# A change to a kernel

A Trainium2 kernel in raw Bass. Each change is traced through the code before it is run; then its result is given, and at the end why.

## The inputs

From the reference program:

~~~python
kernel_name = 'mk_recurrent_d1_jaxref_r4_8e75fa'
~~~

The reference program's inputs, by name, type and shape:

~~~text
L0_attn_x: float32 [8, 1024, 256]
L0_attn_Wq: float32 [256, 256]
L0_attn_Wk: float32 [256, 256]
L0_attn_Wv: float32 [256, 256]
L0_attn_Wo: float32 [256, 256]
L0_attn_rel_emb: float32 [32, 16]
L0_ffn_router_weight: float32 [8, 256]
L0_ffn_gate_up_proj: float32 [8, 512, 256]
L0_ffn_down_proj: float32 [8, 256, 256]
~~~

## The kernel

This version passes the check below. Parts that the changes do not touch are left out, as marked.

~~~python
from contextlib import ExitStack
import concourse.bass as bass
from concourse import mybir
F32 = mybir.dt.float32
BF16 = mybir.dt.bfloat16
I32 = mybir.dt.int32
U32 = mybir.dt.uint32
ALU = mybir.AluOpType
ACT = mybir.ActivationFunctionType
AX = mybir.AxisListType
P = 128
B, S, D = 8, 1024, 256
H, HD = 16, 16
G = 4
NG = H // G
T = S // P
NT = B * T
KD = D // P
E, F = 8, 256
NU = B * NG
EPS = 1e-5
BIG = 1.0e30
LOWEST = -3.0e38
NBUCKET = 32
NREL = 2 * P + P
QCAP = B * S
NX = 2 * B * S // P + E
DUMMY = E * QCAP
NROW = DUMMY + E * P
QTERM = (0, 0, 0, 1, 1, 2)
KTERM = (0, 1, 2, 0, 1, 0)
NTERM = len(QTERM)
KROWS = NTERM * HD
MROWS = 3
def phase_a(nc, x, cst, xs, xT_dram, slots_dram, dl_dram, fvec_dram, frow_dram, tab, unused):
    with ExitStack() as ctx:
        def sb(name, shape, dt=F32):
            return ctx.enter_context(nc.sbuf_tensor("a_" + name, shape, dt))
        def sem(name):
            return ctx.enter_context(nc.semaphore("a_" + name))
        ps = ctx.enter_context(nc.psum_tensor("a_ps", [P, 8, 512], F32))
# ... lines 42 to 117 left out
        CST = 16 * 7
# ... lines 119 to 125 left out
            def load(blk, j):
                sp.dma_start(xb[:, j], x[bass.ds(blk * S, S), :].rearrange("(t p) d -> p t d", p=P)
                             ).then_inc(x_loaded[j], 16)
            def store(blk, j):
                sp.wait_ge(xT_ready, blk * 4 + 4)
                sp.dma_start(xT_dram[bass.ds(blk, 1)].rearrange("o p k s -> (o p) k s"),
                             xT[:, j]).then_inc(xT_stored[j], 16)
                sp.wait_ge(slot_ready, blk + 1)
                sp.dma_start(slots_dram[bass.ds(blk, 1)].rearrange("o p s -> (o p) s"),
                             slot[:, j]).then_inc(slot_stored[j], 16)
                sp.dma_start(dl_dram[bass.ds(blk, 1)].rearrange("o p s -> (o p) s"),
                             dl[:, j]).then_inc(slot_stored[j], 16)
# ... lines 138 to 166 left out
            def scatter(blk, j):
                pool.wait_ge(xn_ready, blk * T + T)
                pool.wait_ge(slot_ready, blk + 1)
                pool.sem_inc(ppassed, 1)
                for c in range(2):
                    for t in range(T):
                        nc.gpsimd.indirect_dma_start(
                            xs[:, :], bass.IndirectOffsetOnAxis(ap=slot[:, j, c * T + t:c * T + t + 1], axis=0),
                            xn[:, j, t, :], None).then_inc(scattered[j], 16)
# ... lines 176 to 188 left out
        def _(act):
            def block_(i, j):
                blk = i * 2 + j
                act.wait_ge(var_ready, blk + 1)
                nc.scalar.activation(sd[:], var[:], ACT.Sqrt).then_inc(sd_ready, 1)
                if not isinstance(i, int):
                    act.wait_ge(xT_stored[j], i * 16)
                for c in range(4):
                    act.wait_ge(xnT_psum, blk * 4 + c + 1)
                    nc.scalar.copy(xT[:, j, :, c * 256:(c + 1) * 256],
                                   ps[:, c % 2, :].rearrange("p (k s) -> p k s", k=KD)
                                   ).then_inc(xT_ready, 1)
# ... lines 201 to 206 left out
        def _(v):
            n = [0]
            V = nc.vector
            def seq(ins):
                ins.then_inc(dve, 1)
                n[0] += 1
                v.wait_ge(dve, base[0] + n[0])
                return ins
# ... lines 215 to 222 left out
            def block_(i, j):
# ... lines 224 to 241 left out
                seq(V.tensor_tensor(rstd[:], r0[:], r3[:], ALU.mult))
                if not isinstance(i, int):
                    v.wait_ge(scattered[j], i * (16 * 2 * T))
                    v.wait_ge(xnT_psum, blk * 4 - 4)
# ... lines 246 to 264 left out
                for t in range(T):
                    ins = V.tensor_tensor(acum[:, t + 1, :], acum[:, t, :], both[:, t, :], ALU.add)
                    if t < T - 1:
                        seq(ins)
                    else:
                        ins.then_inc(acum_ready, 1)
                v.wait_ge(pos_psum, blk + 1)
# ... lines 272 to 275 left out
                seq(V.tensor_copy(acum[:, 0, :], acum[:, T, :]))
                if not isinstance(i, int):
                    v.wait_ge(slot_stored[j], i * 32)
                for c in range(2):
# ... lines 280 to 288 left out
            with v.Fori(1, B // 2) as i:
                n[0] = 0
                base[0] = i * per + start
                for j in range(2):
                    block_(i, j)
            assert n[0] == per
            n[0] = 0
            base[0] = start + per * (B // 2)
# ... lines 297 to 325 left out
        def _(pe):
            M = nc.tensor
# ... lines 328 to 331 left out
            def block_(i, j):
                blk = i * 2 + j
                past = not isinstance(blk, int) or blk >= 1
                for c in range(4):
                    pe.wait_ge(xn_ready, blk * T + 2 * c + 2)
# ... lines 337 to 366 left out
def phase_b(nc, cst, xs, ys, tab):
    U = 4
    with ExitStack() as ctx:
        def sb(name, shape, dt=F32):
            return ctx.enter_context(nc.sbuf_tensor("b_" + name, shape, dt))
        def sem(name):
            return ctx.enter_context(nc.semaphore("b_" + name))
        ps = ctx.enter_context(nc.psum_tensor("b_ps", [P, 8, 512], F32))
# ... lines 375 to 398 left out
        def fixed(t):
            return isinstance(t, int)
        def loop(eng, body):
            for j in range(U):
                body(0, j)
            with eng.Fori(1, NX // U - 1) as i:
                for j in range(U):
                    body(i, j)
            for j in range(U):
                body(NX // U - 1, j)
        block = ctx.enter_context(nc.Block())
        @block.sync
        def _(sp):
            sp.dma_start(ident[:], cst["ident"]).then_inc(w_loaded, 16)
            sp.dma_start(wgu[:], cst["wgu"]).then_inc(w_loaded, 16)
            sp.dma_start(wd[:], cst["wd"]).then_inc(w_loaded, 16)
            def body(i, j):
                t = i * U + j
                if not fixed(t) or t >= U:
                    sp.wait_ge(xT_psum, t - U + 1)
                row = nc.sync.value_load(tab[0:1, 0, bass.ds(t, 1)], min_val=0, max_val=NROW - P)
                sp.dma_start(xt[:, j, :], xs[bass.ds(row, P), :]).then_inc(x_loaded[j], 16)
            loop(sp, body)
        @block.gpsimd
        def _(pool):
            def body(i, j):
                t = i * U + j
                pool.wait_ge(y_ready, t + 1)
                pool.dma_start(ys[bass.ds(t * P, P), :], y[:, j % 2, :]).then_inc(y_stored[j % 2], 16)
            loop(pool, body)
            for n in range(2):
                pool.wait_ge(y_stored[n], 16 * (NX // 2))
        @block.tensor
        def _(pe):
            M = nc.tensor
            pe.wait_ge(w_loaded, 48)
            def transpose_x(i, jj):
                t, j = i * U + jj, jj % U
                pe.wait_ge(x_loaded[j], (i + jj // U) * 16 + 16)
                if not fixed(t) or t >= 2:
                    pe.wait_ge(xT_ready, t - 1)
                for k in range(KD):
                    ins = M.transpose(xt_ps[:, j % 2, k * P:(k + 1) * P], xt[:, j, k * P:(k + 1) * P], ident[:])
                ins.then_inc(xT_psum, 1)
            def gate_up(t, j, e):
                pe.wait_ge(xT_ready, t + 1)
                if not fixed(t) or t >= 2:
                    pe.wait_ge(h_ready, t - 1)
                for k in range(KD):
                    ins = M.matmul(gu_ps[:, j % 2, :], xT[:, j % 2, k, :],
                                   wgu[:, bass.ds(e, 1), k, :].rearrange("p o n -> p (o n)"),
                                   start=(k == 0), stop=(k == KD - 1))
                ins.then_inc(gu_psum, 1)
            def transpose_h(t, j):
                pe.wait_ge(h_ready, t + 1)
                if not fixed(t) or t >= 2:
                    pe.wait_ge(hT_ready, t - 1)
                for k in range(KD):
                    ins = M.transpose(ht_ps[:, j % 2, k * P:(k + 1) * P], h[:, j % 2, k * P:(k + 1) * P], ident[:])
                ins.then_inc(hT_psum, 1)
            def down(t, j, e):
                pe.wait_ge(hT_ready, t + 1)
                if not fixed(t) or t >= 2:
                    pe.wait_ge(y_ready, t - 1)
                for k in range(KD):
                    ins = M.matmul(y_ps[:, j % 2, 0:D], hT[:, j % 2, k, :],
                                   wd[:, bass.ds(e, 1), k, :].rearrange("p o n -> p (o n)"),
                                   start=(k == 0), stop=(k == KD - 1))
                ins.then_inc(y_psum, 1)
            def expert(t):
                return nc.tensor.value_load(tab[0:1, 1, bass.ds(t, 1)], min_val=0, max_val=E - 1)
            def body(i, j):
                t = i * U + j
                if not fixed(t) or t < NX - 1:
                    transpose_x(i, j + 1)
                gate_up(t, j, expert(t))
                if not fixed(t) or t >= 1:
                    transpose_h(t - 1, (j - 1) % U)
                if not fixed(t) or t >= 2:
                    down(t - 2, (j - 2) % U, expert(t - 2))
            transpose_x(0, 0)
# ... lines 480 to 484 left out
        def _(act):
            def copy_x(t, j):
                act.wait_ge(xT_psum, t + 1)
                if not fixed(t) or t >= 2:
                    act.wait_ge(gu_psum, t - 1)
                nc.scalar.copy(xT[:, j % 2].rearrange("p k s -> p (k s)"),
                               xt_ps[:, j % 2, 0:D]).then_inc(xT_ready, 1)
            def tanh(t, j):
                act.wait_ge(gu_psum, t + 1)
                if not fixed(t) or t >= 2:
                    act.wait_ge(ga_ready, t - 1)
                nc.scalar.activation(th[:, j % 2, :], gu_ps[:, j % 2, 0:F], ACT.Tanh,
                                     scale=0.5).then_inc(th_ready, 1)
            def copy_h(t, j):
                act.wait_ge(hT_psum, t + 1)
                if not fixed(t) or t >= 2:
                    act.wait_ge(y_psum, t - 1)
                nc.scalar.copy(hT[:, j % 2].rearrange("p k s -> p (k s)"),
                               ht_ps[:, j % 2, 0:F]).then_inc(hT_ready, 1)
            def body(i, j):
                t = i * U + j
                if not fixed(t) or t < NX - 1:
                    copy_x(t + 1, (j + 1) % U)
                tanh(t, j)
                if not fixed(t) or t >= 1:
                    copy_h(t - 1, (j - 1) % U)
            copy_x(0, 0)
# ... lines 512 to 514 left out
        def _(v):
            V = nc.vector
            def swiglu(t, j):
                v.wait_ge(th_ready, t + 1)
                V.scalar_tensor_tensor(out=ga[:, j % 2, :], in0=th[:, j % 2, :], scalar=1.0,
                                       in1=gu_ps[:, j % 2, 0:F], op0=ALU.add, op1=ALU.mult).then_inc(ga_ready, 1)
                v.wait_ge(ga_ready, t + 1)
                if not fixed(t) or t >= 2:
                    v.wait_ge(hT_psum, t - 1)
                V.tensor_tensor(h[:, j % 2, :], gu_ps[:, j % 2, F:2 * F], ga[:, j % 2, :],
                                ALU.mult).then_inc(h_ready, 1)
            def copy_y(i, jj):
                t, j = i * U + jj, jj % U
                v.wait_ge(y_psum, t + 1)
                if not fixed(t) or t >= 2:
                    v.wait_ge(y_stored[j % 2], (i * (U // 2) + jj // 2) * 16)
                V.tensor_copy(y[:, j % 2, :], y_ps[:, j % 2, 0:D]).then_inc(y_ready, 1)
            def body(i, j):
                t = i * U + j
                swiglu(t, j)
                if not fixed(t) or t >= 2:
                    copy_y(i, j - 2)
            loop(v, body)
            copy_y(NX // U, -2)
            copy_y(NX // U, -1)
def phase_c(nc, cst, xT_dram, frow_dram, part_dram, ctx_dram):
    with ExitStack() as ctx:
        def sb(name, shape, dt=F32):
            return ctx.enter_context(nc.sbuf_tensor("c_" + name, shape, dt))
        def sem(name):
            return ctx.enter_context(nc.semaphore("c_" + name))
        ps = ctx.enter_context(nc.psum_tensor("c_ps", [P, 8, 512], F32))
        NS = 3
        st_ps = [ps[:, n, :] for n in range(NS)]
        o_ps = ps[:, 3:5].rearrange("p b n -> p (b n)")
        NR = 3
        ring = [ps[:, 5 + n, :] for n in range(NR)]
        PS = 2 * G
        ident = sb("ident", [P, P])
        wqkv = sb("wqkv", [P, KD, NG, 3 * G * HD])
        cos = sb("cos", [P, T, 2 * G * HD])
        sin = sb("sin", [P, T, 2 * G * HD])
        bias = sb("bias", [P, H, 2 * P])
        biasT = sb("biasT", [P, H, 2 * P])
        xT = sb("xT", [P, KD, S])
        qst = sb("qst", [P, NG, G, S], BF16)
        kst = sb("kst", [P, NG, G, S], BF16)
        vst = sb("vst", [P, NG, T, G, 2 * HD])
        qkf = sb("qkf", [P, T, 2 * G * HD])
        ra = sb("ra", [P, T // 2, 2 * G * HD])
        rb = sb("rb", [P, T // 2, 2 * G * HD])
        qk = sb("qk", [P, T, 2 * G * HD])
        part = [sb(f"part{n}", [P, S], BF16) for n in range(3)]
        rest = sb("rest", [P, S])
        mp = sb("mp", [P, G * T, 3])
        mx = sb("mx", [P, G * T])
        mpart = [sb(f"mpart{n}", [G * T, P], BF16) for n in range(3)]
        mr = sb("mr", [G * T, P])
        prob = sb("prob", [P, PS, S])
        oT = sb("oT", [P, S])
        rs = sb("rs", [P, T * G])
        cn = sb("cn", [P, 2, T, G * HD])
        w_loaded = sem("w_loaded")
        bias_loaded = sem("bias_loaded")
        kones = sem("kones")
        vones = sem("vones")
        mp_set = sem("mp_set")
        passed = sem("passed")
        x_loaded = sem("x_loaded")
        ring_full = sem("ring_full")
        qkf_ready = sem("qkf_ready")
        v_ready = sem("v_ready")
        rope_step = sem("rope_step")
        qk_ready = sem("qk_ready")
        p0_ready = sem("p0_ready")
        flat_ready = sem("flat_ready")
        rest_ready = sem("rest_ready")
        p1_ready = sem("p1_ready")
        p2_ready = sem("p2_ready")
        part_stored = sem("part_stored")
        stack_loaded = [sem(f"stack_loaded{n}") for n in range(2)]
        max_done = sem("max_done")
        mx_ready = sem("mx_ready")
        mr_ready = sem("mr_ready")
        m_ready = sem("m_ready")
        m_loaded = sem("m_loaded")
        st_full = sem("st_full")
        biased = sem("biased")
        exped = sem("exped")
        pv_done = sem("pv_done")
        oT_ready = sem("oT_ready")
        o_ready = sem("o_ready")
        rs_ready = sem("rs_ready")
        cn_ready = sem("cn_ready")
        cn_stored = [sem(f"cn_stored{n}") for n in range(2)]
        NW = 4
        NSTACK = 6
        def max_items():
            out = []
            for qt in range(T):
                last = (qt + 1) * P
                near = min(last, 512)
                per = 512 // near
                for h0 in range(0, G, per):
                    out.append(("near", qt, h0, per, last - near, near))
                far = last - near
                if far:
                    per = 512 // far if far <= 256 else 1
                    for h0 in range(0, G, per):
                        out.append(("far", qt, h0, per, 0, far))
            return out
        MAXI = max_items()
        NMAX = len(MAXI)
        PROJ = [("proj", p) for p in range(T // 2)]
        QKT = [("qkT", c) for c in range(2)]
        FULL = MAXI[:6] + PROJ + MAXI[6:22] + QKT + MAXI[22:] + [("mT",)]
        NI = len(FULL)
        assert NI % NR == 0 and len(PROJ + QKT) % NR == 0
        PIECES = [(kt, h, c, min(S - kt * P, c + 512))
                  for kt in range(T) for h in range(G) for c in range(0, S - kt * P, 512)]
        NP = len(PIECES)
        UPTO = [sum(1 for p in PIECES if p[0] <= kt) for kt in range(T)]
        assert NP % NS == 0
        def ring_items(with_max, with_proj):
            if with_max and with_proj:
                return FULL
            return MAXI + [("mT",)] if with_max else PROJ + QKT if with_proj else []
        LEAD = 7
        WEIGHT = 400
        def plan(u, with_max, with_proj):
            todo = ring_items(with_max, with_proj)
            early, filling = isinstance(u, int) and u <= 0, isinstance(u, int) and u < 0
            out, n, q = [], 0, 0
            def ring_item():
                nonlocal n
                it = todo[n]
                if it[0] == "mT" and not filling:
                    return
                out.append(("ring", n, it))
                n += 1
            while n < len(todo) and (filling or n < LEAD):
                ring_item()
                if n == 2 and not early:
                    out.append(("last",))
                if n == 5 and not early:
                    out.append(("back",))
                if n == LEAD and not early:
                    out.append(("norm",))
            if filling:
                return out + ([("p1", 0), ("p1", 1)] if with_proj else [])
            if not todo and not early:
                out += [("last",), ("back",), ("norm",)]
            total = sum(S - kt * P + WEIGHT for kt in range(T) for h in range(G))
            done = 0
            second = []
            for kt in range(T):
                for h in range(G):
                    for c in (p for p in PIECES if p[:2] == (kt, h)):
                        out.append(("piece", q, c))
                        q += 1
                    if h == 1 and kt:
                        out.append(("pv", kt - 1))
                    done += S - kt * P + WEIGHT
                    if second and kt * G + h >= second[0]:
                        out += [("p1", 0), ("p1", 1)]
                        second = []
                    at = n
                    while n < len(todo) - 1 and (n - LEAD + 1) * total * MAX_BY <= (len(todo) - 1 - LEAD) * done:
                        if todo[n] == QKT[1]:
                            second = [kt * G + h + 3]
                        ring_item()
                    if todo and at == n == len(todo) - 1 and kt * G + h >= MT_AT:
                        out.append(("ring", n, todo[n]))
                        n += 1
            assert n == len(todo) and q == NP and not second
            return out
        MAX_BY = 0.9
        MT_AT = 0
        def ring_no(u, r):
            return r if isinstance(u, int) and u == -2 else u * NI + (NI + len(PROJ + QKT) + r)
        def run(eng, body):
            body(-2, -1, NG - 2, False, True)
            body(-1, -1, NG - 1, True, True)
            for j in range(NG):
                body(j, 0, j, True, True)
            with eng.Fori(1, B - 1) as i:
                for j in range(NG):
                    body(i * NG + j, i, j, True, True)
            for j in range(NG):
                u = NU - NG + j
                body(u, B - 1, j, u < NU - 1, u < NU - 2)
        def later(u, n):
            return not isinstance(u, int) or u >= n
        block = ctx.enter_context(nc.Block())
        @block.sync
        def _(sp):
            def load_x(b):
                if later(b, 1):
                    sp.wait_ge(v_ready, b * NG * (T // 2))
                sp.dma_start(xT[:], xT_dram[bass.ds(b, 1)].rearrange("o p k s -> (o p) k s")
                             ).then_inc(x_loaded, 16)
            def load_stacks(u, j):
                for n, ready in enumerate((p0_ready, p1_ready, p2_ready)):
                    sp.wait_ge(ready, u * 2 + 2)
                    sp.dma_start(part_dram[n], part[n][:]).then_inc(part_stored, 16)
                sp.wait_ge(part_stored, u * 48 + 48)
                half = G * HD * S
                for stack, terms, at in ((qst, QTERM, 0), (kst, KTERM, half)):
                    t = 0
                    while t < NTERM:
                        step = terms[t + 1] - terms[t] if t + 1 < NTERM else 0
                        n = 1
                        while step >= 0 and t + n < NTERM and terms[t + n] - terms[t + n - 1] == step:
                            n += 1
                        src = bass.AP(tensor=part_dram.tensor, offset=terms[t] * 2 * half + at,
                                      ap=[[step * 2 * half, n], [G * S, HD], [1, G * S]])
                        sp.dma_start(stack[t * HD:(t + n) * HD, j % NG].rearrange("p h s -> p (h s)"),
                                     src).then_inc(stack_loaded[j % 2], 16)
                        t += n
            def load_m(u, j):
                sp.wait_ge(m_ready, u * 3 + 3)
                for n in range(3):
                    sp.dma_start(qst[KROWS + n:KROWS + n + 1, j % NG, :, :].rearrange("o h (q i) -> o (h q) i", i=P),
                                 mpart[n][:]).then_inc(m_loaded, 16)
            def store(u, j, b):
                sp.wait_ge(cn_ready, u + 1)
                sp.dma_start(ctx_dram[bass.ds(b * S, S), j * G * HD:(j + 1) * G * HD]
                             .rearrange("(t p) d -> p t d", p=P), cn[:, j % 2]).then_inc(cn_stored[j % 2], 16)
            load_x(0)
            for dst, name in ((wqkv, "wqkv"), (ident, "ident"), (cos, "cos"), (sin, "sin")):
                sp.dma_start(dst[:], cst[name]).then_inc(w_loaded, 16)
            def body(u, i, j, with_max, with_proj):
                if later(u, 1):
                    store(u - 1, (j - 1) % NG, i if j else i - 1)
                if with_proj:
                    if later(u, -1):
                        sp.wait_ge(stack_loaded[(j + 1) % 2], (i * 2 + (j + 1) // 2 + 1) * 16 * NSTACK)
                    load_stacks(u + 2, (j + 2) % NG)
                    if j == 1 and not (isinstance(i, int) and i == B - 1):
                        load_x(i + 1)
                if with_max:
                    load_m(u + 1, (j + 1) % NG)
            run(sp, body)
            store(NU - 1, NG - 1, B - 1)
            for n in range(2):
                sp.wait_ge(cn_stored[n], 16 * (NU // 2))
        @block.tensor
        def _(pe):
            M = nc.tensor
            def take(u, todo, r):
                k = 0
                if r < NR:
                    if isinstance(u, int) and u == -2:
                        return
                    todo = PROJ + QKT if isinstance(u, int) and u == -1 else FULL
                    r += len(todo)
                    k = -1
                it = todo[r - NR]
                if it[0] == "proj":
                    pe.wait_ge(v_ready, (u + (2 + k)) * (T // 2) + (it[1] + 1))
                elif it[0] == "qkT":
                    pe.wait_ge(flat_ready, (u + (2 + k)) * 2 + (it[1] + 1))
                elif it[0] == "mT":
                    pe.wait_ge(mr_ready, (u + (1 + k)) + 1)
                else:
                    pe.wait_ge(max_done, (u + (1 + k)) * NMAX + (MAXI.index(it) + 1))
            def proj(i, j, p, bank):
                if p == 0 and j % NG == 0:
                    pe.wait_ge(x_loaded, (i + j // NG) * 16 + 16)
                for t in range(2):
                    for k in range(KD):
                        ins = M.matmul(bank[:, t * 256:t * 256 + 3 * G * HD],
                                       xT[:, k, (2 * p + t) * P:(2 * p + t + 1) * P],
                                       wqkv[:, k, j % NG, :], start=(k == 0), stop=(k == KD - 1))
                ins.then_inc(ring_full, 1)
            def qkT(u, c, bank):
                pe.wait_ge(qk_ready, u * 2 + c + 1)
                for t in range(4):
                    ins = M.transpose(bank[:, t * P:(t + 1) * P], qk[:, 4 * c + t, :], ident[:])
                ins.then_inc(ring_full, 1)
            def maxi(u, i, j, it, bank):
                if it == MAXI[0]:
                    pe.wait_ge(stack_loaded[j % 2], (i * 2 + (j // 2 + 1)) * (16 * NSTACK))
                kind, qt, h0, per, k0, keys = it
                for h in range(h0, h0 + per):
                    c = (h - h0) * keys
                    ins = M.matmul(bank[:, c:c + keys], qst[0:KROWS, j % NG, h, qt * P:(qt + 1) * P],
                                   kst[0:KROWS, j % NG, h, k0:k0 + keys], start=True, stop=True)
                ins.then_inc(ring_full, 1)
            def mT(u, bank):
                pe.wait_ge(mx_ready, u + 1)
                M.transpose(bank[0:G * T, 0:P], mx[:], ident[:]).then_inc(ring_full, 1)
            def piece(u, j, q, kt, h, c, e):
                if q == 0:
                    pe.wait_ge(m_loaded, u * 48 + 48)
                if later(u, 1) or q >= NS:
                    pe.wait_ge(exped, u * NP + q - NS + 1)
                M.matmul(st_ps[q % NS][:, 0:e - c], kst[0:KROWS + MROWS, j, h, kt * P:(kt + 1) * P],
                         qst[0:KROWS + MROWS, j, h, kt * P + c:kt * P + e],
                         start=True, stop=True).then_inc(st_full, 1)
            def pv(u, g, kt):
                pe.wait_ge(exped, u * NP + UPTO[kt])
                if kt == 0 and later(u, 1):
                    pe.wait_ge(cn_ready, u)
                q0 = kt * P
                for c0, c1 in ((q0, 512), (max(q0, 512), S)):
                    if c0 >= c1:
                        continue
                    for h in range(G):
                        ins = M.matmul(o_ps[32 * h:32 * h + 32, c0:c1], vst[:, g, kt, h, :],
                                       prob[:, (kt * G + h) % PS, c0 - q0:c1 - q0],
                                       start=(kt == 0), stop=(kt == (3 if c1 == 512 else T - 1)))
                ins.then_inc(pv_done, 1)
            def back(u):
                pe.wait_ge(oT_ready, u + 1)
                for t in range(T):
                    ins = M.transpose(o_ps[:, t * P:(t + 1) * P], oT[:, t * P:(t + 1) * P], ident[:])
                ins.then_inc(o_ready, 1)
            def body(u, i, j, with_max, with_proj):
                todo = ring_items(with_max, with_proj)
                for st in plan(u, with_max, with_proj):
                    if st[0] == "piece":
                        piece(u, j, st[1], *st[2])
                    elif st[0] == "pv":
                        pv(u, j, st[1])
                    elif st[0] == "last":
                        pv(u - 1, (j - 1) % NG, T - 1)
                    elif st[0] == "back":
                        back(u - 1)
                    elif st[0] == "ring":
                        r, it = st[1:]
                        bank = ring[r % NR]
                        take(u, todo, r)
                        if it[0] == "proj":
                            proj(i, j + 2, it[1], bank)
                        elif it[0] == "qkT":
                            qkT(u + 2, it[1], bank)
                        elif it[0] == "mT":
                            mT(u + 1, bank)
                        else:
                            maxi(u + 1, i, j + 1, it, bank)
            pe.wait_ge(w_loaded, 16 * NW)
            pe.wait_ge(kones, 1)
            pe.wait_ge(vones, 2)
            run(pe, body)
            pv(NU - 1, NG - 1, T - 1)
            back(NU - 1)
        @block.vector
        def _(v):
            V = nc.vector
            V.memset(mp[:], LOWEST).then_inc(mp_set, 1)
            v.wait_ge(mp_set, 1)
            V.memset(kst[KROWS:KROWS + MROWS].rearrange("p a h s -> p (a h s)"), 1.0).then_inc(kones, 1)
            v.wait_ge(bias_loaded, 16 * 2 * H)
            def maxi(u, j, it, bank):
                kind, qt, h0, per, k0, keys = it
                bank = bank[:, 0:per * keys].rearrange("p (h k) -> p h k", h=per)
                out = mp[:].rearrange("p (h q) n -> p h q n", h=G)[:, h0:h0 + per, qt, :]
                if kind == "near":
                    wn = min(2 * P, keys)
                    if keys > wn:
                        V.tensor_reduce(out[:, :, 1], bank[:, :, 0:keys - wn], AX.X, ALU.max)
                    else:
                        v.sem_inc(passed, 1)
                    for h in range(per):
                        ins = V.tensor_tensor_reduce(
                            out=bank[:, h, keys - wn:keys], in0=bank[:, h, keys - wn:keys],
                            in1=biasT[:, (j % NG) * G + h0 + h, 2 * P - wn:2 * P],
                            scale=1.0, scalar=LOWEST, op0=ALU.add, op1=ALU.max,
                            accum_out=out[:, h, 0:1])
                else:
                    ins = V.tensor_reduce(out[:, :, 2], bank, AX.X, ALU.max)
                ins.then_inc(max_done, 1)
                if it == MAXI[-1]:
                    v.wait_ge(max_done, u * NMAX + NMAX)
                    V.tensor_reduce(mx[:], mp[:], AX.X, ALU.max).then_inc(mx_ready, 1)
            def mT(u, bank):
                if later(u, 1):
                    v.wait_ge(m_loaded, u * 48)
                src = bank[0:G * T, 0:P]
                V.tensor_scalar(mpart[0][:], src, -1.0, None, ALU.mult).then_inc(m_ready, 1)
                v.wait_ge(m_ready, u * 3 + 1)
                V.scalar_tensor_tensor(out=mr[:], in0=src, scalar=-1.0, in1=mpart[0][:], op0=ALU.mult,
                                       op1=ALU.subtract).then_inc(mr_ready, 1)
                v.wait_ge(mr_ready, u + 1)
                V.tensor_copy(mpart[1][:], mr[:]).then_inc(m_ready, 1)
                v.wait_ge(m_ready, u * 3 + 2)
                V.tensor_tensor(mpart[2][:], mr[:], mpart[1][:], ALU.subtract).then_inc(m_ready, 1)
            def add_bias(u, j, q, kt, h):
                v.wait_ge(st_full, u * NP + q + 1)
                w = min(2 * P, S - kt * P)
                V.tensor_tensor(st_ps[q % NS][:, 0:w], st_ps[q % NS][:, 0:w],
                                bias[:, j * G + h, 0:w], ALU.add).then_inc(biased, 1)
            def norm(u, i, jj):
                j = jj % NG
                v.wait_ge(o_ready, u + 1)
                heads = o_ps.rearrange("p (h z) -> p h z", z=2 * HD)
                V.reciprocal(rs[:], heads[:, :, HD]).then_inc(rs_ready, 1)
                v.wait_ge(rs_ready, u + 1)
                if later(u, 2):
                    v.wait_ge(cn_stored[j % 2], (i * 2 + jj // 2) * 16)
                V.tensor_tensor(cn[:, j % 2].rearrange("p t (h z) -> p (t h) z", z=HD), heads[:, :, 0:HD],
                                rs[:].unsqueeze(2).to_broadcast([P, T * G, HD]), ALU.mult).then_inc(cn_ready, 1)
            def body(u, i, j, with_max, with_proj):
                for st in plan(u, with_max, with_proj):
                    if st[0] == "piece" and st[2][2] == 0:
                        add_bias(u, j, st[1], *st[2][:2])
                    elif st[0] == "norm":
                        norm(u - 1, i, j - 1)
                    elif st[0] == "ring" and st[2][0] not in ("proj", "qkT"):
                        r, it = st[1:]
                        v.wait_ge(ring_full, ring_no(u, r) + 1)
                        if it[0] == "mT":
                            mT(u + 1, ring[r % NR])
                        else:
                            maxi(u + 1, j + 1, it, ring[r % NR])
            run(v, body)
            norm(NU - 1, B - 1, NG - 1)
        @block.scalar
        def _(act):
            for h in range(H):
                act.dma_start(biasT[:, h, :], bass.AP(tensor=frow_dram.tensor, offset=(h * P * 2 + 1) * NREL + P - 1,
                                                      ap=[[2 * NREL - 1, P], [1, 2 * P]])).then_inc(bias_loaded, 16)
            for h in range(H):
                act.dma_start(bias[:, h, :], bass.AP(tensor=frow_dram.tensor, offset=h * P * 2 * NREL + P - 1,
                                                     ap=[[2 * NREL - 1, P], [1, 2 * P]])).then_inc(bias_loaded, 16)
            act.wait_ge(vones, 2)
            def proj(u, j, p, bank):
                src = bank.rearrange("p (t c) -> p t c", t=2)
                w = 2 * G * HD
                at = slice(2 * p, 2 * p + 2)
                nc.scalar.copy(qkf[:, at, :], src[:, :, 0:w]).then_inc(qkf_ready, 1)
                nc.scalar.copy(vst[:, j % NG, at, :, 0:HD],
                               src[:, :, w:w + G * HD].rearrange("p t (h z) -> p t h z", z=HD)).then_inc(v_ready, 1)
            def qkT(u, c, bank):
                at = slice(c * 512, (c + 1) * 512)
                if later(u, 1) and c == 0:
                    act.wait_ge(part_stored, u * 48)
                nc.scalar.copy(part[0][:, at], bank).then_inc(p0_ready, 1)
                nc.scalar.copy(rest[:, at], bank).then_inc(flat_ready, 1)
            def second(u, c):
                act.wait_ge(rest_ready, u * 2 + c + 1)
                nc.scalar.copy(part[1][:, c * 512:(c + 1) * 512],
                               rest[:, c * 512:(c + 1) * 512]).then_inc(p1_ready, 1)
            def piece(u, q, kt, h, c, e):
                if h == 0 and c == 0 and (later(u, 1) or kt >= 2):
                    act.wait_ge(pv_done, u * T + (kt - 1))
                if c == 0:
                    act.wait_ge(biased, u * (T * G) + (kt * G + h + 1))
                else:
                    act.wait_ge(st_full, u * NP + q + 1)
                nc.scalar.activation(prob[:, (kt * G + h) % PS, c:e], st_ps[q % NS][:, 0:e - c],
                                     ACT.Exp).then_inc(exped, 1)
            def copy_o(u):
                act.wait_ge(pv_done, u * T + T)
                nc.scalar.copy(oT[:], o_ps).then_inc(oT_ready, 1)
            def body(u, i, j, with_max, with_proj):
                for st in plan(u, with_max, with_proj):
                    if st[0] == "piece":
                        piece(u, st[1], *st[2])
                    elif st[0] == "last":
                        copy_o(u - 1)
                    elif st[0] == "p1":
                        second(u + 2, st[1])
                    elif st[0] == "ring" and st[2][0] in ("proj", "qkT"):
                        r, it = st[1:]
                        act.wait_ge(ring_full, ring_no(u, r) + 1)
                        if it[0] == "proj":
                            proj(u + 2, j + 2, it[1], ring[r % NR])
                        else:
                            qkT(u + 2, it[1], ring[r % NR])
            run(act, body)
            copy_o(NU - 1)
        @block.gpsimd
        def _(pool):
            nc.gpsimd.memset(vst[:], 0.0).then_inc(vones, 1)
            pool.wait_ge(vones, 1)
            nc.gpsimd.memset(vst[:, :, :, :, HD:HD + 1], 1.0).then_inc(vones, 1)
            pool.wait_ge(w_loaded, 16 * NW)
            def unit(u):
                wh = G * HD // 2
                def halves(a):
                    return a.rearrange("p t (a z) -> p t a z", a=2)
                for c in range(2):
                    at = slice(4 * c, 4 * c + 4)
                    pool.wait_ge(qkf_ready, u * 4 + (2 * c + 2))
                    if later(u, 1) or c:
                        pool.wait_ge(qk_ready, u * 2 + c)
                    nc.gpsimd.tensor_tensor(ra[:], qkf[:, at, :], cos[:, at, :], ALU.mult).then_inc(rope_step, 1)
                    for o in range(2):
                        to, of = slice(o * wh, (o + 1) * wh), slice((1 - o) * wh, (2 - o) * wh)
                        nc.gpsimd.tensor_tensor(halves(rb[:])[:, :, :, to], halves(qkf[:, at, :])[:, :, :, of],
                                                halves(sin[:, at, :])[:, :, :, to], ALU.mult).then_inc(rope_step, 1)
                    pool.wait_ge(rope_step, u * 6 + (3 * c + 3))
                    nc.gpsimd.tensor_tensor(qk[:, at, :], ra[:], rb[:], ALU.add).then_inc(qk_ready, 1)
                for c in range(2):
                    at = slice(c * 512, (c + 1) * 512)
                    pool.wait_ge(flat_ready, u * 2 + (c + 1))
                    nc.gpsimd.tensor_tensor(rest[:, at], rest[:, at], part[0][:, at],
                                            ALU.subtract).then_inc(rest_ready, 1)
                for c in range(2):
                    at = slice(c * 512, (c + 1) * 512)
                    pool.wait_ge(p1_ready, u * 2 + (c + 1))
                    nc.gpsimd.tensor_tensor(part[2][:, at], rest[:, at], part[1][:, at],
                                            ALU.subtract).then_inc(p2_ready, 1)
            unit(0)
            with pool.Fori(1, NU) as u:
                unit(u)
def phase_d(nc, x, cst, ctx_dram, ys, slots_dram, dl_dram, unused, out):
    with ExitStack() as ctx:
        def sb(name, shape, dt=F32):
            return ctx.enter_context(nc.sbuf_tensor("d_" + name, shape, dt))
        def sem(name):
            return ctx.enter_context(nc.semaphore("d_" + name))
        ps = ctx.enter_context(nc.psum_tensor("d_ps", [P, 8, 512], F32))
        ident = sb("ident", [P, P])
        wo = sb("wo", [P, KD, D])
        slot = sb("slot", [P, B, 2 * T], U32)
        yf = sb("yf", [P, B, 2 * T])
        yg = sb("yg", [P, B, 2 * T])
        yi = sb("yi", [P, B, 2 * T], U32)
        dl = sb("dl", [P, B, T])
        ex = sb("ex", [P, B, T])
        den = sb("den", [P, B, T])
        w1 = sb("w1", [P, B, T])
        w2 = sb("w2", [P, B, T])
        cx = sb("cx", [P, 2, T, D])
        xr = sb("xr", [P, 2, T, D])
        y1 = sb("y1", [P, 2, T, D])
        y2 = sb("y2", [P, 2, T, D])
        cT = sb("cT", [P, 2, D])
        fa = sb("fa", [P, 2, D])
        fb = sb("fb", [P, 2, D])
        th = sb("th", [P, 2, D])
        fc = sb("fc", [P, 2, D])
        fd = sb("fd", [P, 2, D])
        ob = sb("ob", [P, 2, T, D])
        cst_loaded = sem("cst_loaded")
        w_ready = sem("w_ready")
        w_step = sem("w_step")
        y_step = sem("y_step")
        yi_ready = sem("yi_ready")
        c_loaded = [sem(f"c_loaded{n}") for n in range(2)]
        x_loaded = [sem(f"x_loaded{n}") for n in range(2)]
        y_loaded = [sem(f"y_loaded{n}") for n in range(2)]
        cT_psum = sem("cT_psum")
        cT_ready = sem("cT_ready")
        s_psum = sem("s_psum")
        fa_ready = sem("fa_ready")
        fb_ready = sem("fb_ready")
        th_ready = sem("th_ready")
        fc_ready = sem("fc_ready")
        fd_ready = sem("fd_ready")
        o_ready = sem("o_ready")
        o_stored = [sem(f"o_stored{n}") for n in range(2)]
        block = ctx.enter_context(nc.Block())
        def old(b, n):
            return not isinstance(b, int) or b >= n
        @block.sync
        def _(sp):
            sp.dma_start(ident[:], cst["ident"]).then_inc(cst_loaded, 16)
            sp.dma_start(wo[:], cst["wo"]).then_inc(cst_loaded, 16)
            sp.dma_start(slot[:], slots_dram.rearrange("b p s -> p b s")).then_inc(cst_loaded, 16)
            sp.dma_start(dl[:], dl_dram.rearrange("b p s -> p b s")).then_inc(cst_loaded, 16)
            for b in range(B):
                j = b % 2
                if b >= 2:
                    sp.wait_ge(cT_psum, (b - 1) * T)
                    sp.wait_ge(o_ready, (b - 1) * T)
                rows = slice(b * S, (b + 1) * S)
                sp.dma_start(cx[:, j], ctx_dram[rows, :].rearrange("(t p) d -> p t d", p=P)).then_inc(c_loaded[j], 16)
                sp.dma_start(xr[:, j], x[rows, :].rearrange("(t p) d -> p t d", p=P)).then_inc(x_loaded[j], 16)
                if b >= 1:
                    sp.wait_ge(o_ready, b * T)
                    sp.dma_start(out[(b - 1) * S:b * S, :].rearrange("(t p) d -> p t d", p=P),
                                 ob[:, 1 - j]).then_inc(o_stored[1 - j], 16)
            sp.wait_ge(o_ready, B * T)
            sp.dma_start(out[(B - 1) * S:B * S, :].rearrange("(t p) d -> p t d", p=P),
                         ob[:, (B - 1) % 2]).then_inc(o_stored[(B - 1) % 2], 16)
            for n in range(2):
                sp.wait_ge(o_stored[n], 16 * (B // 2))
        @block.gpsimd
        def _(pool):
            pool.wait_ge(yi_ready, 1)
            for b in range(B):
                if b >= 2:
                    pool.wait_ge(fb_ready, (b - 1) * T)
                for t in range(T):
                    for c, y in ((0, y1), (1, y2)):
                        nc.gpsimd.indirect_dma_start(
                            y[:, b % 2, t, :], None, ys[:, :],
                            bass.IndirectOffsetOnAxis(ap=yi[:, b, c * T + t:c * T + t + 1], axis=0)
                        ).then_inc(y_loaded[b % 2], 16)
        @block.tensor
        def _(pe):
            M = nc.tensor
            pe.wait_ge(cst_loaded, 64)
            def tile(i, b, t):
                pass
# ... lines 1114 to 1130 left out
        def _(act):
            act.wait_ge(cst_loaded, 64)
            nc.scalar.activation(ex[:], dl[:], ACT.Exp).then_inc(w_step, 1)
            for i in range(NT):
                act.wait_ge(cT_psum, i + 1)
                if i >= 2:
                    act.wait_ge(s_psum, i - 1)
                nc.scalar.copy(cT[:, i % 2, :], ps[:, i % 2, 0:D]).then_inc(cT_ready, 1)
                act.wait_ge(fb_ready, i + 1)
                if i >= 2:
                    act.wait_ge(fc_ready, i - 1)
                nc.scalar.activation(th[:, i % 2, :], fb[:, i % 2, :], ACT.Tanh, scale=0.5).then_inc(th_ready, 1)
        @block.vector
        def _(v):
            V = nc.vector
# ... lines 1146 to 1164 left out
            def mix(i):
                b, t = i // T, i % T
                if t == 0:
                    v.wait_ge(y_loaded[b % 2], 32 * T * (b // 2 + 1))
                    v.wait_ge(x_loaded[b % 2], 16 * (b // 2 + 1))
                V.tensor_scalar(fa[:, i % 2, :], y1[:, b % 2, t, :], w1[:, b, t:t + 1], None,
                                ALU.mult).then_inc(fa_ready, 1)
                v.wait_ge(fa_ready, i + 1)
                V.scalar_tensor_tensor(out=fb[:, i % 2, :], in0=y2[:, b % 2, t, :], scalar=w2[:, b, t:t + 1],
                                       in1=fa[:, i % 2, :], op0=ALU.mult, op1=ALU.add).then_inc(fb_ready, 1)
            def gate(i):
# ... lines 1176 to 1183 left out
                v.wait_ge(fd_ready, i + 1)
                if t == 0 and b >= 2:
                    v.wait_ge(o_stored[b % 2], 16 * (b // 2))
                V.scalar_tensor_tensor(out=ob[:, b % 2, t, :], in0=fd[:, i % 2, :], scalar=0.5,
# ... lines 1188 to 1193 left out
def build(nc, x, cst, out):
    xs = nc.dram_tensor("queue_x", [NROW, D], F32, kind="Internal").ap()
    ys = nc.dram_tensor("tiles_y", [NX * P, D], F32, kind="Internal").ap()
    xT_dram = nc.dram_tensor("xT", [B, P, KD, S], F32, kind="Internal").ap()
    slots_dram = nc.dram_tensor("slots", [B, P, 2 * T], U32, kind="Internal").ap()
    dl_dram = nc.dram_tensor("logit_diff", [B, P, T], F32, kind="Internal").ap()
    fvec_dram = nc.dram_tensor("bias_by_distance", [H, 2, NREL], F32, kind="Internal").ap()
    frow_dram = nc.dram_tensor("bias_rows", [H, P, 2, NREL], F32, kind="Internal").ap()
    part_dram = nc.dram_tensor("parts", [3, P, S], BF16, kind="Internal").ap()
    ctx_dram = nc.dram_tensor("context", [B * S, D], F32, kind="Internal").ap()
    with nc.sbuf_tensor("tile_table", [1, 2, NX], I32) as tab, nc.sbuf_tensor("unused", [P, E], F32) as unused:
# ... lines 1205 to 1218 left out
    def rope_table(t):
        q = np.repeat(t * scale, G, axis=1)
        k = np.repeat(t, G, axis=1)
        return np.ascontiguousarray(np.concatenate([q, k], 1).reshape(T, P, 2 * G * HD).transpose(1, 0, 2)).astype(f32)
# ... lines 1223 to 1245 left out
def kernel(L0_attn_x, L0_attn_Wq, L0_attn_Wk, L0_attn_Wv, L0_attn_Wo, L0_attn_rel_emb,
# ... lines 1247 to 1250 left out
    def rows(w):
        return np.ascontiguousarray(np.asarray(w).reshape(KD, P, -1).transpose(1, 0, 2))
# ... lines 1253 to 1269 left out
    aps = {n: nc.dram_tensor("in_" + n, a.shape, mybir.dt.from_np(a.dtype), kind="ExternalInput").ap()
           for n, a in data.items()}
    out = nc.dram_tensor("out", [B * S, D], F32, kind="ExternalOutput").ap()
# ... lines 1273 to 1276 left out
~~~

## The check

Each version is built for the chip and then run in the instruction-level simulator with its race detector on. The run must end, and the outputs must be finite and agree with the reference within bounds. A version can fail by a data race, a semaphore race, a deadlock, NaN or inf, wrong values, a read of memory that it has not written, or a refusal by the build. The simulator fills memory that was never written with NaN and refuses most reads of bytes that still belong to an earlier tile.

## Change 1, to the kernel above

~~~diff
--- before.py
+++ after.py
@@ -703,6 +703,17 @@
             for j in range(NG):
                 u = NU - NG + j
                 body(u, B - 1, j, u < NU - 1, u < NU - 2)
+        LAG = 2
+        def vector_order(plan):
+            queue = []
+            for st in plan:
+                if st[0] == "ring" and st[2][0] in ("near", "far"):
+                    queue.append(st)
+                    while len(queue) > (0 if st[2] == MAXI[-1] else LAG):
+                        yield queue.pop(0)
+                else:
+                    yield st
+            assert not queue
         def later(u, n):
             return not isinstance(u, int) or u >= n
         block = ctx.enter_context(nc.Block())
@@ -916,7 +927,7 @@
                 V.tensor_tensor(cn[:, j % 2].rearrange("p t (h z) -> p (t h) z", z=HD), heads[:, :, 0:HD],
                                 rs[:].unsqueeze(2).to_broadcast([P, T * G, HD]), ALU.mult).then_inc(cn_ready, 1)
             def body(u, i, j, with_max, with_proj):
-                for st in plan(u, with_max, with_proj):
+                for st in vector_order(plan(u, with_max, with_proj)):
                     if st[0] == "piece" and st[2][2] == 0:
                         add_bias(u, j, st[1], *st[2][:2])
                     elif st[0] == "norm":
~~~

### Trace

1. Hunk by hunk.
 Hunk 1 (after `run`): adds `LAG = 2` and the Python generator `vector_order(plan)`. It holds back "near"/"far" ring entries in a list and yields all other entries at once. It touches no buffer itself.
 Hunk 2 (vector `body`): `plan(...)` becomes `vector_order(plan(...))`. On the vector queue this moves the `maxi` reductions, which read ring banks 5 to 7, write `mp` and increment `max_done`, relative to `add_bias` (`st_ps` banks 0 to 2, `biased`), `norm` and `mT`. The PE and ACT orders stay as in `plan`, and SP's order is unchanged.

2. Names and build. The parameter `plan` shadows the function only inside the generator, and the call passes `plan(u, with_max, with_proj)`, which is a list. `MAXI` is defined above. `st[2]` is a tuple such as `("near", qt, h0, per, k0, keys)`, and `MAXI[-1]` is unique in the list. At `MAXI[-1]` the threshold is 0, so the queue drains and `assert not queue` holds. When `todo` is empty or only `PROJ + QKT`, nothing is queued. No operand or instruction is new. This closes.

3. Order among the maxima. The queue is first in, first out, so `max_done` counts the same items in the same order as PE's `MAXI.index(it) + 1`. The wait `v.wait_ge(ring_full, ring_no(u, r) + 1)` travels with its own `r`, so each delayed reduction still waits for its own bank to be filled. `mT` follows `MAXI[-1]` in `FULL`, after the drain. Data order closes here.

4. Bank reuse. May PE overwrite a bank that vector now reads later? `take` makes PE wait on `max_done` of `todo[r - NR]` before filling ring entry r, so a late read only makes PE later. There is no race. The question becomes whether PE can be made to wait for ever.

5. Sizes. The items of `max_items()` per qt are 1, 2, 4, 4, 4+1, 4+2, 4+4 and 4+4, so `NMAX` = 38. `FULL` has 38 + 4 + 2 + 1 = 45 entries, and 45 % 3 = 0, as the assert asks. Entries 0..5 are MAXI[0..5], 6..9 are the four projections, and 10 onward are MAXI[6..21].

6. What vector consumes, and when. With `LAG` 2, MAXI[k] is yielded when MAXI[k+2] enters the queue. Among consecutive maxima, entry r-3 is thus consumed on reaching entry r-1, just in time for PE's wait at r. At the projection block this changes: after entry 5 the queue holds MAXI[4] and MAXI[5], and only MAXI[0..3] have run. Projections do not enter the queue, so MAXI[4] is released only when vector reaches entry 10 (MAXI[6]).

7. What PE needs in that block.
 Entry 6 needs entry 3, MAXI[3], which was consumed at entry 5. That is satisfied.
 Entry 7 needs entry 4: `pe.wait_ge(max_done, (u + (1 + k)) * NMAX + (MAXI.index(it) + 1))` with MAXI[4].
 So PE's entry 7 needs vector to reach entry 10 in its own walk. Does vector meet anything blocking between 7 and 10?

8. Filling trip, u = -2: only `PROJ + QKT`, which vector skips. u = -1: `filling` is true, so all 45 entries come with no pieces between. Vector skips the projections, appends MAXI[6] and at once runs MAXI[4] with its own `ring_full` wait, which PE has already met. PE's entry 7 goes on. MAXI[5] is released at MAXI[7] (entry 11); PE's entry 8 waits for it, and vector first needs only MAXI[4]. The same holds at QKT. The trip ends with `max_done` = 38, and `mT` gives `m_ready` for unit 0. No hang here.

9. Trip u = 0. Entries 0..6 come first, from `n < LEAD` = 7, and `early` drops last, back and norm. Then come the pieces. `total` = 4 × (8192 - 3584 + 3200) = 31232, and 0.9 × total = 28108.8. The right factor is 45 - 1 - 7 = 37. The next entry n is placed when (n - 6) × 28108.8 <= 37 × done, so entries 7, 8, 9 and 10 need done of about 760, 1520, 2280 and 3039. Each head at kt = 0 adds 1024 + 400 = 1424.
 After h = 0, done = 1424: entry 7 only.
 After h = 1, done = 2848: entries 8 and 9.
 After h = 2, done = 4272: entries 10 and 11.
 Plan order is therefore: pieces q0, q1; ring 7; pieces q2, q3; ring 8, 9; pieces q4, q5; ring 10. Pieces do lie between entries 7 and 10.

10. Run of u = 0. PE issues entries 0..6 once their waits are met, then `piece` q0 and q1 after `m_loaded` >= 48. `st_full` reaches 2. At entry 7 PE waits for `max_done` >= 38 + 5 = 43.
 Vector has run MAXI[0..3], so `max_done` = 42. It runs `add_bias` for q0, has no work for q1 (c = 512) and skips ring 7. At q2 it executes `v.wait_ge(st_full, u * NP + q + 1)`, that is `st_full` >= 3.
 q2 is issued by PE only after entry 7. The MAXI[4] reduction stands behind q2, q4 and ring 10 on vector's queue.

11. Can anything else break the cycle? `max_done` is incremented only in vector's `maxi`, and `st_full` only in PE's `piece`. The Trainium skill states that VectorE's queue is strict FIFO and that MATMULs start and complete in program order, so neither engine skips past its wait. ACT completes `exped` for q0 and q1, then waits for `ring_full` of entry 7, so it cannot help. GpSimd and SP wait on what ACT produces. The cycle is PE entry 7 → vector MAXI[4] → vector q2 → PE q2 → PE entry 7.

12. Remaining place: the two QKT entries in the middle raise the same question, because two held maxima precede them while PE needs the banks. It lies later and does not change the first failure. No unprinted line takes part: `plan`, `take`, `add_bias` and `piece` are all printed.

13. Weighing. Counts, data order and build rules close in steps 2 to 4. The cycle of steps 9 to 11 holds on every schedule, in the first unit of phase c that has pieces, before any output is written. Forecast: the run stops in a deadlock between the tensor and vector queues at u = 0.

Verdict before the run: it deadlocks (chance of passing: 2 in 100).

### Result

The version deadlocked.

~~~text
DeadlockException: Deadlock detected!
simulate(): machine quiescent with 64 timeline(s) still parked — deadlock:
  core 0 I-10293: parked on SemWait { wait: SyncWait { sync_type: semaphore, id: 156, ant_name: Some("c_ring_full"), wait_mode: sem_ge_imm, wait_value: Some(59), wait_reg: None }, receive_overhead_ns: 8 }
  core 0 I-12402: parked on SemWait { wait: SyncWait { sync_type: semaphore, id: 157, ant_name: Some("c_qkf_ready"), wait_mode: sem_ge_reg, wait_value: None, wait_reg: Some("Pool_tmp_12398") }, receive_overhead_ns: 8 }
[cut]
~~~

## Trying a fix

Steps 9 to 11 found it: `c_ring_full` 59 is 45 + 6 + 7 + 1, ACT's wait for entry 7 at u = 0; Pool's `c_qkf_ready` follows; the rest is cut. Each projection or `qkT` entry must release one held maximum, covering step 12 too.

~~~diff
--- before.py
+++ after.py
@@ -713,4 +713,6 @@
                         yield queue.pop(0)
                 else:
+                    if st[0] == "ring" and queue:
+                        yield queue.pop(0)
                     yield st
             assert not queue
~~~

Vector now releases entry r - 3 by entry r - 1 everywhere: entries 6 and 7 release MAXI[4] and MAXI[5], and entries 26 and 27 release those at 24 and 25. PE's waits therefore look only backwards in the plan. The guard covers u = -2, where nothing is held, and `MAXI[-1]` still empties the queue. Counts and bank guards are unchanged, so the remaining risk is an unseen race in the reordered vector work, which seems small. Chance of passing: 94 in 100.

The patched version passed the check.

The run confirms that the patch cures the fault (not run on a chip). Neither the projection nor the `qkT` releases were tested alone. `LAG = 2` still holds between maxima; across those entries the hold is shortened. "Each projection or `qkT` entry must release one held maximum" is too wide: entries 8 and 9 find `queue` empty and release none, and need not. Entry 6 need not release either: a release of MAXI[4] at entry 7 and of MAXI[5] at entry 8 would still be in time, since vector would wait before them for nothing that PE issues later (not run).

## Why change 1 failed

`vector_order` counts its lag in held maxima, but PE's `todo[r - NR]` in `take` counts ring entries of every kind. Before the change vector ran each maximum at its own place in `plan`, so PE's wait looked only backwards. By the Trainium skill's pages on TensorE and PSUM, VectorE's queue is strict FIFO and MATMULs run in program order, so a chip would hang too (not run).

The trace in hindsight. The forecast was right. Steps 6, 7, 9 and 10 decided it and hold: the hold across the projections, the pieces between entries 7 and 10, and the count that is one short. ACT parked at entry 7 of u = 0 has passed q0 and q1, so the u = -1 trip of step 8 completed.

Step 1 is too wide: no maximum moves past `mT`, because `MAXI[-1]` empties the queue first. Step 12 left QKT open. Entry 27 needs MAXI[20] (entry 24), held until entry 28. Done is 16592 after the first head of kt = 3, enough for 27 (about 15954), not for 28 (about 16714), so pieces lie between and it would block as well (not run, masked). The patched version frees entry 24 at entry 26 and entry 25 at entry 27.

To carry over. When one engine's consumption of ring entries is delayed against a shared plan, measure the delay in ring entries of every kind, since that is what the producer's bank reuse counts. Then look, between the delayed entry's own place and its release, for a wait on something that the producer issues only after it has waited for that entry.
